# A change to a kernel

A Trainium2 kernel in raw Bass. Each change is traced through the code before it is run; then its result is given, and at the end why.

## The inputs

The reference program's inputs, by name, type and shape:

~~~text
x: float32 [6250, 128]
src: int32 [106250]
dst: int32 [106250]
edge_attr_128: float32 [106250, 128]
edge_weight: float32 [106250]
L0_gnn_W1: float32 [3, 128, 128]
L0_gnn_b1: float32 [3, 128]
L0_gnn_g1: float32 [3, 128]
L0_gnn_be1: float32 [3, 128]
L0_gnn_W2: float32 [3, 128, 128]
L0_gnn_b2: float32 [3, 128]
L0_gnn_gbn: float32 [2, 128]
L0_gnn_bbn: float32 [2, 128]
L1_gnn_W1: float32 [128, 128]
L1_gnn_b1: float32 [128]
L1_gnn_W2: float32 [128, 128]
L1_gnn_b2: float32 [128]
L2_gnn_W_l: float32 [128, 128]
L2_gnn_b_l: float32 [128]
L2_gnn_W_r: float32 [128, 128]
L2_gnn_gamma: float32 [128]
L2_gnn_beta: float32 [128]
L3_gnn_W_pool: float32 [128, 128]
L3_gnn_b_pool: float32 [128]
L3_gnn_W1_self: float32 [128, 128]
L3_gnn_W1_neigh: float32 [128, 128]
L3_gnn_b1: float32 [128]
L3_gnn_W2_self: float32 [128, 128]
L3_gnn_W2_neigh: float32 [128, 128]
L3_gnn_b2: float32 [128]
~~~

## The kernel

This version passes the check below. Parts that the changes do not touch are left out, as marked.

~~~python
import numpy as np
from contextlib import ExitStack
import concourse.bass as bass
from concourse import mybir
N = 6250
E = 106250
D = 128
GT = 8
G = 2 * -(-E // (2 * 128 * GT))
T = G * GT
EP = T * 128
GE = GT * 128
W = 128
NCOPY = 4
NR = N + 150
BLK = 625
NBLK = N // BLK
TN = 125
TPB = BLK // TN
YW = D + 1
BIG = 3.0e38
MAX_PASS = 4
BN_EPS = 1e-5
NORM_EPS = 1e-12
def build_program(nc, a, out):
    F32, I32, BF16 = mybir.dt.float32, mybir.dt.int32, mybir.dt.bfloat16
    ALU, ACT, AX = mybir.AluOpType, mybir.ActivationFunctionType, mybir.AxisListType
    ctx = ExitStack()
    with ctx:
        def sb(name, shape, dt=F32):
            return ctx.enter_context(nc.sbuf_tensor(name, shape, dt))
        def sem(name):
            return ctx.enter_context(nc.semaphore(name))
        table = nc.dram_tensor("table", [NR, D], F32).ap()
        ysum = [nc.dram_tensor(f"ysum{k}", [NR, YW], F32).ap() for k in range(NCOPY)]
        start_penalty = nc.dram_tensor("start_penalty", [G, GE], F32).ap()
        X = sb("X", [128, N])
        H = sb("H", [128, N + W])
        A = sb("A", [128, N + W])
        B = sb("B", [128, N])
        DEG = sb("DEG", [128, N + W])
        WS = H
        gbuf = [sb(f"gbuf{b}", [128, GT, D]) for b in range(2)]
        sel = [sb(f"sel{b}", [128, GT, W]) for b in range(2)]
        SS = [sb(f"SS{b}", [128, BLK]) for b in range(2)]
        ST = [sb(f"ST{b}", [128, TPB, D]) for b in range(2)]
        src_i = sb("src_i", [128, T + 2 * GT], I32)
# ... lines 48 to 55 left out
        ident = sb("ident", [128, 128])
# ... lines 57 to 65 left out
        cf = sb("cf", [128, 5])
# ... lines 67 to 70 left out
        wt = {n: weights[:, i, :] for i, n in enumerate(wnames)}
        vec = {n: vectors[:, i:i + 1] for i, n in enumerate(vnames)}
# ... lines 73 to 80 left out
        before = B[:, 0:GE].rearrange("p (k e) -> p k e", k=GT)
# ... lines 82 to 102 left out
        PS = ctx.enter_context(nc.psum_tensor("PS", [128, 4096], F32))
        blk_ps = [PS[:, 1024 * b:1024 * b + BLK] for b in range(2)]
        row_ps = [PS[:, 2048 + 1024 * b:2048 + 1024 * b + TPB * 128] for b in range(2)]
# ... lines 106 to 125 left out
        ysum_zeroed = sem("ysum_zeroed")
# ... lines 127 to 131 left out
        pass_clear = sem("pass_clear")
# ... lines 133 to 138 left out
        lin_src = sem("lin_src")
        lin_full = sem("lin_full")
        lin_taken = sem("lin_taken")
        aff_done = sem("aff_done")
# ... lines 143 to 146 left out
        ss_ready = sem("ss_ready")
        ss_kept = sem("ss_kept")
        rows_full = sem("rows_full")
        rows_staged = sem("rows_staged")
# ... lines 151 to 171 left out
        scattered = [sem(f"scattered{k}") for k in range(NCOPY)]
# ... lines 173 to 180 left out
        def cols(i, b):
            return bass.ds(i * (2 * BLK) + b * BLK, BLK)
        def tiles(i, b, ahead=0):
            return bass.ds(i * (2 * GT) + (b + ahead) * GT, GT)
        def bc(col, n):
            return col.to_broadcast([128, n])
        def rows_written(eng, n):
            for b in range(2):
                eng.wait_ge(rows_out[b], 16 * (NBLK // 2) * n)
# ... lines 190 to 206 left out
        def q_sel(q):
            return q * (G + 1) - (1 if q > MAX_PASS else 0)
        def gathered_value(q, i):
            return i * (16 * GT) + 16 * GT * (1 + q * (G // 2))
        def pe_sum(pe, q, extra=None):
# ... lines 212 to 226 left out
        def pe_max(pe, q):
            def weigh(i, b):
                pe.wait_ge(gathered[b], gathered_value(q, i))
                pe.wait_ge(diag_ready, i * 2 + (b + 1))
                pe.wait_ge(scanned, i * 2 + (b + 1))
                for k in range(GT):
                    last = nc.tensor.matmul(msg_ps[b][:, k * 128:(k + 1) * 128], gbuf[b][:, k, :],
                                            diag[:, k, :], start=True, stop=True)
                last.then_inc(msg_full, 1)
            def ends(i, b):
                pe.wait_ge(scanned, i * 2 + (b + 3))
                pe.wait_ge(rev_kept, i * 2 + (b + 1))
                for k in range(GT):
                    last = nc.tensor.transpose(rev_ps[:, k * 128:(k + 1) * 128],
                                               scan[b][:, k * 128:(k + 1) * 128], ident[:, :])
                last.then_inc(rev_full, 1)
                pe.wait_ge(rev_kept, i * 2 + (b + 2))
                pe.wait_ge(sel_ready, q_sel(q) + i * 2 + (b + 1))
                pe.wait_ge(placed, q * G + i * 2 + (b + 1))
                for k in range(GT):
                    last = nc.tensor.matmul(agg_ps[b], scan_rows[:, k, :], sel[b][:, k, :],
                                            start=(k == 0), stop=(k == GT - 1))
                last.then_inc(summed, 1)
            weigh(0, 0)
            with pe.Fori(0, G // 2 - 1) as i:
                weigh(i, 1)
                ends(i, 0)
                weigh(i + 1, 0)
                ends(i, 1)
            weigh(G // 2 - 1, 1)
            ends(G // 2 - 1, 0)
            ends(G // 2 - 1, 1)
            pe.wait_ge(placed, G * (q + 1) + 2)
        def act_max(act):
            def diagonals(i, b):
                act.wait_ge(msg_full, i * 2 + (b + 2))
                for k in range(GT):
                    last = nc.scalar.activation(diag[:, k, :], ident[:, :], ACT.Copy,
                                                scale=ew[:, bass.ds(i * (2 * GT) + (b * GT + k), 1)])
                last.then_inc(diag_ready, 1)
            def keep(i, b):
                act.wait_ge(rev_full, i * 2 + (b + 1))
                act.wait_ge(summed, MAX_PASS * G + i * 2 + (b + 2))
                nc.scalar.activation(scan_rows_flat, rev_ps, ACT.Copy).then_inc(rev_kept, 1)
            diagonals(0, 0)
            with act.Fori(0, G // 2 - 1) as i:
                diagonals(i, 1)
                keep(i, 0)
                diagonals(i + 1, 0)
                keep(i, 1)
            diagonals(G // 2 - 1, 1)
            keep(G // 2 - 1, 0)
            keep(G // 2 - 1, 1)
        def dve_max(dve, q, clears):
            fill_first(dve)
            dve_clear(dve)
            dve.wait_ge(pass_clear, clears)
            with dve.Fori(0, G // 2) as i:
                for b in range(2):
# ... lines 286 to 290 left out
                    nc.vector.tensor_tensor_scan(scan[b], pen[b], msg_ps[b], scan[1 - b][:, GE - 1:GE],
                                                 ALU.add, ALU.max).then_inc(scanned, 1)
                    fill_slots(dve, i, b, 2)
                    build_sel(dve, sel[b], at, is_end).then_inc(sel_ready, 1)
                    dve.wait_ge(summed, q * G + i * 2 + (b + 3))
                    dve.wait_ge(placed, q * G + i * 2 + (b + 2))
                    nc.vector.tensor_tensor(out=A[:, bass.ds(base, W)], in0=A[:, bass.ds(base, W)],
                                            in1=agg_ps[b], op=ALU.add).then_inc(placed, 1)
            dve.wait_ge(placed, 2 + G * (q + 1))
        def sp_max(sp):
            with sp.Fori(0, G // 2) as i:
                for b in range(2):
                    sp.wait_ge(scanned, i * 2 + (b + 1))
                    sp.dma_start(pen[b], start_penalty[bass.ds(i * 2 + b, 1), :].to_broadcast([128, GE])
                                 ).then_inc(pen_in[b], 16)
        def dve_clear(dve, extra=None):
            nc.vector.memset(A[:, :], 0.0).then_inc(pass_clear, 1)
            if extra is not None:
                nc.vector.memset(extra[:, :], 0.0).then_inc(pass_clear, 1)
        def fill_slots(dve, i, b, ahead):
            nc.vector.tensor_copy(idx_slot[b][:, :], src_i[:, tiles(i, b, ahead)]).then_inc(idx_ready, 1)
        def fill_first(dve):
            for b in range(2):
                nc.vector.tensor_copy(idx_slot[b][:, :], src_i[:, b * GT:(b + 1) * GT]).then_inc(idx_ready, 1)
        def build_sel(dve, where, at, scale=None):
            if scale is None:
                return nc.vector.tensor_tensor(
                    out=where[:, :, :], in0=iota[:, :].unsqueeze(1).to_broadcast([128, GT, W]),
                    in1=keyloc[:, at(0, GT)].unsqueeze(2).to_broadcast([128, GT, W]), op=ALU.is_equal)
            for k in range(GT):
                last = nc.vector.tensor_scalar(where[:, k, :], iota[:, :], keyloc[:, at(k, 1)],
                                               scale[:, at(k, 1)], ALU.is_equal, ALU.mult)
            return last
        def dve_sum(dve, q, extra=None, scale=None, extra_cols=None, clears=0):
            def one_group(i, b, ahead):
                g = b + ahead
                at = lambda k, n: bass.ds(i * (2 * GT) + (g * GT + k), n)
                if extra_cols is not None:
                    nc.vector.tensor_copy(col_slot[g % 2][:, :], extra_cols[:, at(0, GT)])
                build_sel(dve, sel[g % 2], at, scale).then_inc(sel_ready, 1)
            fill_first(dve)
            dve_clear(dve, extra)
            one_group(0, 0, 0)
            dve.wait_ge(pass_clear, clears)
            with dve.Fori(0, G // 2) as i:
                for b in range(2):
                    base = dve.value_load(base_i[0:1, bass.ds(i * 2 + b, 1)], min_val=0, max_val=N)
                    one_group(i, b, 1)
                    dve.wait_ge(summed, q * G + i * 2 + (b + 3))
                    fill_slots(dve, i, b, 2)
                    dve.wait_ge(placed, q * G + i * 2 + (b + 2))
                    last = nc.vector.tensor_tensor(out=A[:, bass.ds(base, W)], in0=A[:, bass.ds(base, W)],
                                                   in1=agg_ps[b], op=ALU.add)
                    if extra is not None:
                        last = nc.vector.tensor_tensor(out=extra[:, bass.ds(base, W)],
                                                       in0=extra[:, bass.ds(base, W)],
                                                       in1=extra_ps[b], op=ALU.add)
                    last.then_inc(placed, 1)
            dve.wait_ge(placed, 2 + G * (q + 1))
        def block_matmul(ps, left, src, i, b, start, stop):
            nc.tensor.matmul(ps[:, 0:512], left, src[:, bass.ds(i * (2 * BLK) + b * BLK, 512)],
                             start=start, stop=stop)
            return nc.tensor.matmul(ps[:, 512:BLK], left,
                                    src[:, bass.ds(i * (2 * BLK) + (b * BLK + 512), BLK - 512)],
                                    start=start, stop=stop)
        def pe_linear(pe, n, terms, after_src=None, free=None):
            with pe.Fori(0, NBLK // 2) as i:
                for b in range(2):
                    if after_src is not None:
                        pe.wait_ge(after_src[0], after_src[1] + i * 2 + (b + 1))
                    if free is not None:
                        pe.wait_ge(free[0], free[1])
                    pe.wait_ge(lin_taken, NBLK * n + i * 2 + (b + 1))
                    for j, (w, src) in enumerate(terms):
                        last = block_matmul(blk_ps[b], wt[w], src, i, b, j == 0, j == len(terms) - 1)
                    last.then_inc(lin_full, 1)
            pe.wait_ge(lin_taken, NBLK * (n + 1) + 2)
        def act_linear(act, n, func, bias, dst):
            with act.Fori(0, NBLK // 2) as i:
                for b in range(2):
                    act.wait_ge(lin_full, NBLK * n + i * 2 + (b + 1))
                    nc.scalar.activation(dst[:, cols(i, b)], blk_ps[b], func, bias=vec[bias]).then_inc(lin_taken, 1)
        def act_rows_of(act, r, src, after):
            with act.Fori(0, NBLK // 2) as i:
                for b in range(2):
                    act.wait_ge(after[0], after[1] + i * 2 + (b + 1))
                    act.wait_ge(rows_full, NBLK * r + i * 2 + (b + 1))
                    nc.scalar.activation(SS[b][:, :], src[:, cols(i, b)], ACT.Copy).then_inc(ss_ready, 1)
                    act_row(act, r, i, b)
        def act_affine(act, m, src, dst=None, ss=None):
            act.wait_ge(bn_coef, m + 1)
            def both(i):
                for b in range(2):
                    if ss is not None:
                        act.wait_ge(rows_full, NBLK * ss + i * 2 + (b + 1))
                        act.wait_ge(ss_kept, NBLK * ss + i * 2 + (b + 1))
                    ins = nc.scalar.activation(dst[:, cols(i, b)] if ss is None else SS[b][:, :],
                                               src[:, cols(i, b)], ACT.Relu, bias=cf[:, 4:5], scale=cf[:, 3:4])
                    if ss is None:
                        ins.then_inc(aff_done, 1)
                    else:
                        ins.then_inc(ss_ready, 1)
                        act_row(act, ss, i, b)
            first = 1 if ss == 0 else 0
            if first:
                both(0)
            with act.Fori(first, NBLK // 2) as i:
                both(i)
        def dve_stats(dve, n, s, src):
            with dve.Fori(0, NBLK // 2) as i:
                for b in range(2):
                    dve.wait_ge(lin_taken, NBLK * n + i * 2 + (b + 3))
                    for h, (lo, w) in enumerate(((0, 313), (313, 312))):
                        nc.vector.bn_stats(stats[:, bass.ds(i * 4 + (2 * b + h), 1), :].rearrange("p a s -> p (a s)"),
                                           src[:, bass.ds(i * (2 * BLK) + (b * BLK + lo), w)]
                                           ).then_inc(stats_done, 1)
        def dve_batchnorm(dve, m, gamma, beta):
            dve.wait_ge(stats_done, 2 * NBLK * (m + 1))
            nc.vector.bn_aggr(mv[:, :], stats[:, :, :].rearrange("p a s -> p (a s)")).then_inc(bn_var, 1)
            dve.wait_ge(bn_sd, m + 1)
            link(dve, nc.vector.reciprocal(cf[:, 1:2], cf[:, 0:1]))
            link(dve, nc.vector.tensor_tensor(out=cf[:, 3:4], in0=cf[:, 1:2], in1=vec[gamma], op=ALU.mult))
            link(dve, nc.vector.tensor_tensor(out=cf[:, 2:3], in0=cf[:, 3:4], in1=mv[:, 0:1], op=ALU.mult))
            nc.vector.tensor_tensor(out=cf[:, 4:5], in0=vec[beta], in1=cf[:, 2:3],
                                    op=ALU.subtract).then_inc(bn_coef, 1)
        def act_batchnorm(act, m):
            act.wait_ge(bn_var, m + 1)
            nc.scalar.activation(cf[:, 0:1], mv[:, 1:2], ACT.Sqrt, bias=eps_bn[:, :]).then_inc(bn_sd, 1)
        def pe_rows(pe, r):
            with pe.Fori(0, NBLK // 2) as i:
                for b in range(2):
                    pe.wait_ge(ss_ready, NBLK * r + i * 2 + (b + 1))
                    pe.wait_ge(rows_staged, NBLK * r + i * 2 + (b + 1))
                    for j in range(TPB):
                        last = nc.tensor.transpose(row_ps[b][0:TN, j * 128:(j + 1) * 128],
                                                   SS[b][:, j * TN:(j + 1) * TN], ident[:, :])
                    last.then_inc(rows_full, 1)
            pe.wait_ge(rows_staged, NBLK * (r + 1) + 2)
        def act_row(act, r, i, b):
            act.wait_ge(rows_full, NBLK * r + i * 2 + (b + 3))
            if r or not isinstance(i, int):
                act.wait_ge(rows_out[b], 16 * (NBLK // 2) * r + i * 16)
            nc.scalar.activation(ST[b][0:TN, :, :], row_ps[b][0:TN, :].rearrange("p (j f) -> p j f", j=TPB),
                                 ACT.Copy).then_inc(rows_staged, 1)
        def sp_rows(sp, r, where):
            with sp.Fori(0, NBLK // 2) as i:
                for b in range(2):
                    sp.wait_ge(rows_staged, NBLK * r + i * 2 + (b + 3))
                    sp.dma_start(where[cols(i, b), :].rearrange("(j p) f -> p j f", p=TN),
                                 ST[b][0:TN, :, :]).then_inc(rows_out[b], 16)
        def dve_center(dve, n, term, after=None):
            with dve.Fori(0, NBLK // 2) as i:
                for b in range(2):
                    if after is not None:
                        dve.wait_ge(after[0], after[1] + i * 2 + (b + 1))
                    nc.vector.tensor_tensor(out=X[:, cols(i, b)], in0=X[:, cols(i, b)],
                                            in1=term[:, cols(i, b)], op=ALU.add).then_inc(added, 1)
            with dve.Fori(0, NBLK // 2) as i:
                for b in range(2):
                    dve.wait_ge(mean_full, NBLK * n + i * 2 + (b + 1))
                    nc.vector.tensor_tensor(out=X[:, cols(i, b)], in0=X[:, cols(i, b)],
                                            in1=blk_ps[b], op=ALU.subtract).then_inc(centered, 1)
        def pe_center(pe, n):
            with pe.Fori(0, NBLK // 2) as i:
                for b in range(2):
                    pe.wait_ge(added, NBLK * n + i * 2 + (b + 1))
                    pe.wait_ge(centered, NBLK * n + i * 2 + (b + 1))
                    block_matmul(blk_ps[b], mean_m[:, :], X, i, b, True, True).then_inc(mean_full, 1)
            pe.wait_ge(centered, NBLK * (n + 1) + 2)
        def act_norm(act, n, src, sq, eps, after, keep=None, rows=None):
            with act.Fori(0, NBLK // 2) as i:
                for b in range(2):
                    act.wait_ge(after[0], after[1] + i * 2 + (b + 1))
                    nc.scalar.activation(sq[:, cols(i, b)], src[:, cols(i, b)], ACT.Square).then_inc(sq_ready, 1)
            with act.Fori(0, NBLK // 2) as i:
                for b in range(2):
                    act.wait_ge(norm_full, NBLK * n + i * 2 + (b + 1))
                    nc.scalar.activation(sq[:, cols(i, b)], blk_ps[b], ACT.Sqrt, bias=eps).then_inc(sd_ready, 1)
            if rows is not None:
                with act.Fori(0, NBLK // 2) as i:
                    for b in range(2):
                        act.wait_ge(ss_ready, NBLK * rows + i * 2 + (b + 1))
                        if keep is not None:
                            nc.scalar.activation(keep[:, cols(i, b)], SS[b][:, :], ACT.Copy).then_inc(ss_kept, 1)
                        act_row(act, rows, i, b)
        def pe_norm(pe, n, sq, left):
            with pe.Fori(0, NBLK // 2) as i:
                for b in range(2):
                    pe.wait_ge(sq_ready, NBLK * n + i * 2 + (b + 1))
                    pe.wait_ge(sd_ready, NBLK * n + i * 2 + (b + 1))
                    block_matmul(blk_ps[b], left[:, :], sq, i, b, True, True).then_inc(norm_full, 1)
            pe.wait_ge(sd_ready, NBLK * (n + 1) + 2)
        def dve_norm(dve, n, src, sq, floor=None, relu=False, dst=None, rows=None, kept=None):
            with dve.Fori(0, NBLK // 2) as i:
                for b in range(2):
# ... lines 486 to 495 left out
                    if rows is not None:
                        dve.wait_ge(rows_full, NBLK * rows + i * 2 + (b + 1))
                        if kept is not None:
                            dve.wait_ge(ss_kept, kept + i * 2 + (b + 1))
                    to = SS[b][:, :] if rows is not None else dst[:, cols(i, b)]
                    if relu:
                        ins = nc.vector.scalar_tensor_tensor(out=to, in0=src[:, cols(i, b)], scalar=0.0, in1=r,
                                                             op0=ALU.max, op1=ALU.mult)
                    else:
                        ins = nc.vector.tensor_tensor(out=to, in0=src[:, cols(i, b)], in1=r, op=ALU.mult)
                    ins.then_inc(ss_ready if rows is not None else scaled, 1)
            if rows is not None:
                dve.wait_ge(ss_ready, NBLK * (rows + 1))
        def dve_times(dve, dst, other, op, tell, after=None):
            with dve.Fori(0, NBLK // 2) as i:
                for b in range(2):
                    if after is not None:
                        dve.wait_ge(after[0], after[1] + i * 2 + (b + 1))
                    nc.vector.tensor_tensor(out=dst[:, cols(i, b)], in0=dst[:, cols(i, b)],
                                            in1=other[:, cols(i, b)], op=op).then_inc(tell, 1)
        def dve_keep(dve, r):
            with dve.Fori(0, NBLK // 2) as i:
                for b in range(2):
                    dve.wait_ge(ss_ready, NBLK * r + i * 2 + (b + 1))
                    nc.vector.tensor_copy(H[:, cols(i, b)], SS[b][:, :]).then_inc(ss_kept, 1)
        chained = [0]
        def link(dve, ins):
            chained[0] += 1
            ins.then_inc(dve_chain, 1)
            dve.wait_ge(dve_chain, chained[0])
        def dve_scatter(dve):
# ... lines 527 to 558 left out
        def pe_scatter(pe):
            def key_rows(b):
                for k in range(GT):
                    last = nc.tensor.matmul(keyrow_ps[:, k * 128:(k + 1) * 128], bc(col_slot[b][:, k:k + 1], 128),
                                            ident[:, :], start=True, stop=True)
                last.then_inc(kr_full, 1)
# ... lines 565 to 567 left out
            with pe.Fori(0, G // 2) as i:
                for b in range(2):
# ... lines 570 to 581 left out
                    for k in range(GT):
                        last = nc.tensor.matmul(v_ps[:, k, 0:YW], mcount[:, k, :], xwin[b], start=True, stop=True)
                    last.then_inc(v_full, 1)
            pe.wait_ge(v_kept, G + 1)
        def act_scatter(act):
            PER_COPY = 16 * GT // NCOPY
            def one_group(i, b):
                act.wait_ge(m_full, i * 2 + (b + 3))
                act.wait_ge(v_full, i * 2 + (b + 2))
                nc.scalar.activation(mcount, m_ps.rearrange("p (k e) -> p k e", k=GT), ACT.Copy).then_inc(m_kept, 1)
                act.wait_ge(v_full, i * 2 + (b + 3))
                if not isinstance(i, int):
                    for c in range(NCOPY):
                        act.wait_ge(scattered[c], i * (2 * PER_COPY) + PER_COPY * (b - 1))
                nc.scalar.activation(summed_rows[b], v_ps[:, :, 0:YW], ACT.Copy).then_inc(v_kept, 1)
            for b in range(2):
                one_group(0, b)
            with act.Fori(1, G // 2) as i:
                for b in range(2):
                    one_group(i, b)
        def pool_scatter(pool):
            added_to = [pool.alloc_register(f"added_to{c}") for c in range(NCOPY)]
            for c in range(NCOPY):
                pool.reg_mov(added_to[c], 16)
            def one_group(i, b):
                pool.wait_ge(row_idx, i * 2 + (b + 1))
                pool.wait_ge(v_kept, i * 2 + (b + 2))
                for k in range(GT):
                    c = k % NCOPY
                    if k >= NCOPY or b or not isinstance(i, int):
                        pool.wait_ge(scattered[c], pool.snap(added_to[c], min_val=16, max_val=16 * T))
                        pool.reg_add(added_to[c], added_to[c], 16)
                    nc.gpsimd.indirect_dma_start(
                        out=ysum[c], out_offset=bass.IndirectOffsetOnAxis(ap=idx_slot[b][:, k:k + 1], axis=0),
                        in_=summed_rows[b][:, k, :], in_offset=None, compute_op=ALU.add,
                    ).then_inc(scattered[c], 16)
            for b in range(2):
                one_group(0, b)
# ... lines 620 to 622 left out
        def sp_scatter(sp):
            with sp.Fori(0, G // 2) as i:
                for b in range(2):
                    base = sp.value_load(base_i[0:1, bass.ds(i * 2 + b, 1)], min_val=0, max_val=N)
                    sp.wait_ge(v_full, i * 2 + (b + 1))
                    sp.dma_start(xwin[b][:, 0:D], table[bass.ds(base, W), :]).then_inc(xwin_in[b], 16)
        def sp_readback(sp):
            sp.wait_ge(v_kept, G + 1)
            for c in range(NCOPY):
                sp.wait_ge(scattered[c], 16 * T // NCOPY)
            with sp.Fori(0, NBLK // 2) as i:
                for b in range(2):
                    sp.wait_ge(parts_used, i * 2 + (b + 1))
                    for k in range(NCOPY):
                        sp.dma_start(parts[b][:, k * TPB * YW:(k + 1) * TPB * YW].rearrange("p (j f) -> p j f", j=TPB),
                                     ysum[k][cols(i, b), :].rearrange("(j p) f -> p j f", p=TN)
                                     ).then_inc(parts_in[b], 16)
# ... lines 640 to 656 left out
        def pe_readback(pe):
            with pe.Fori(0, NBLK // 2) as i:
                for b in range(2):
                    pe.wait_ge(y_chain, i * 6 + (3 * b + 3))
                    pe.wait_ge(yT_kept, i * 2 + (b + 1))
                    for j in range(TPB):
                        last = nc.tensor.transpose(PS[:, 1024 * b + 128 * j:1024 * b + 128 * j + TN],
                                                   yrow[b][0:TN, j, :], ident[0:TN, 0:TN])
                    last.then_inc(yT_full, 1)
            pe.wait_ge(yT_kept, NBLK + 2)
        def act_readback(act):
            with act.Fori(0, NBLK // 2) as i:
                for b in range(2):
                    act.wait_ge(yT_full, i * 2 + (b + 3))
                    nc.scalar.activation(A[:, cols(i, b)].rearrange("p (j n) -> p j n", j=TPB),
                                         PS[:, 1024 * b:1024 * b + 128 * TPB].rearrange("p (j n) -> p j n", j=TPB)
                                         [:, :, 0:TN], ACT.Copy).then_inc(yT_kept, 1)
        def pool_general(pool, n, source):
            slots = pool.alloc_register(f"general_slots{n}")
            pool.reg_mov(slots, 3 * T * n + 3)
            with pool.Fori(0, T // 2) as i:
                for b in range(2):
                    pool.wait_ge(general_slots, pool.snap(slots, min_val=3, max_val=21 * T))
                    pool.reg_add(slots, slots, 3)
                    nc.gpsimd.indirect_dma_start(
                        out=gbuf[b][:, 0, :], out_offset=None, in_=source,
                        in_offset=bass.IndirectOffsetOnAxis(ap=idx_slot[b][:, 0:1], axis=0),
                    ).then_inc(gathered[b], 16)
        def pe_general(pe, n):
            with pe.Fori(0, T // 2) as i:
                for b in range(2):
                    pe.wait_ge(gathered[b], 16 * (T // 2) * n + i * 16 + 16)
                    nc.tensor.matmul(agg_ps[b], gbuf[b][:, 0, :], sel[b][:, 0, :], start=True, stop=True)
                    nc.tensor.matmul(extra_ps[b], bc(col_slot[b][:, 0:1], 128), ident[:, :],
                                     start=True, stop=True).then_inc(general_full, 1)
            pe.wait_ge(general_used, T * (n + 1))
        def dve_general(dve, n, keys, index, scale=None, extra=None, extra_cols=None, maximum=False):
            nc.vector.memset(A[:, :], -BIG if maximum else 0.0)
            if extra is not None:
                nc.vector.memset(extra[:, :], 0.0)
            dve.drain()
            with dve.Fori(0, T // 2) as i:
                for b in range(2):
                    t = bass.ds(i * 2 + b, 1)
                    nc.vector.tensor_copy(idx_slot[b][:, 0:1], index[:, t]).then_inc(general_slots, 1)
                    nc.vector.tensor_scalar(sel[b][:, 0, :], ident[:, :], ones[:, 0:1] if scale is None
                                            else scale[:, t], None, ALU.mult).then_inc(general_slots, 1)
                    nc.vector.tensor_copy(col_slot[b][:, 0:1], ones[:, 0:1] if extra_cols is None
                                          else extra_cols[:, t]).then_inc(general_slots, 1)
                    dve.wait_ge(general_full, T * n + i * 2 + (b + 1))
                    nc.vector.tensor_copy(tick[:, 3:4], tick[:, 2:3])
                    with dve.Fori(0, 128) as e:
                        key = dve.value_load(keys[0:1, bass.ds(i * 256 + e + b * 128, 1)], min_val=0, max_val=N)
                        col = bass.ds(key, 1)
                        nc.vector.tensor_tensor(out=A[:, col], in0=A[:, col], in1=agg_ps[b][:, bass.ds(e, 1)],
                                                op=ALU.max if maximum else ALU.add)
                        if extra is not None:
                            nc.vector.tensor_tensor(out=extra[:, col], in0=extra[:, col],
                                                    in1=extra_ps[b][:, bass.ds(e, 1)], op=ALU.add)
                        dve.drain()
                    dve.sem_inc(general_used, 1)
            if maximum:
                nc.vector.scalar_tensor_tensor(out=A[:, :], in0=A[:, :], scalar=-0.9 * BIG, in1=A[:, :],
                                               op0=ALU.is_gt, op1=ALU.mult)
                dve.drain()
        def either(eng, usual, general):
            with eng.If(flag[eng] == 0):
                usual()
            with eng.Else():
                general()
        def load_flag(eng):
            eng.wait_ge(flag_ready, 1)
            flag[eng] = eng.snap(eng.value_load(flag_i[0:1, 0:1], min_val=0, max_val=1))
        flag = {}
        @block.sync
        def _(sp):
            for dst, src in ((src_i[:, :], a["src_t"]), (ew[:, :], a["ew_t"]), (X[:, :], a["x_t"]), (weights[:, :, :], a["weights"]),
                             (vectors[:, :], a["vectors"]), (dst_i, a["dst_t"]), (next_i, a["dst_next_t"]),
                             (row_i, a["dst_rows"]), (prev_i, a["dst_prev_rows"]),
                             (key_i, a["src_key_t"])):
                sp.dma_start(dst, src).then_inc(loaded, 16)
            sp.wait_ge(setup_done, 1)
            sp.dma_start(start_penalty, row_pen).then_inc(pen_out, 16)
            sp.dma_start(table[N:NR, :].rearrange("(p r) f -> p (r f)", p=75), H[0:75, 0:2 * D]).then_inc(pen_out, 16)
            for k in range(NCOPY):
                zeroed = ysum[k].rearrange("a b -> (a b)").rearrange("(p c) -> p c", p=128)
                for c in range(5):
                    w = NR * YW // (128 * 5)
                    sp.dma_start(zeroed[:, c * w:(c + 1) * w], H[:, 0:w]).then_inc(ysum_zeroed, 16)
            sp.wait_ge(pen_out, 32)
            sp.wait_ge(ysum_zeroed, 16 * 5 * NCOPY)
            load_flag(sp)
            sp_rows(sp, 0, table)
            sp_rows(sp, 1, table)
            sp_rows(sp, 2, table)
            rows_written(sp, 3)
            with sp.If(flag[sp] == 0):
                sp_scatter(sp)
                sp_readback(sp)
            sp_rows(sp, 3, table)
            sp_rows(sp, 4, table)
            sp_rows(sp, 5, table)
            with sp.If(flag[sp] == 0):
                sp_max(sp)
            sp_rows(sp, 6, table)
            sp_rows(sp, 7, out)
            rows_written(sp, 8)
        @block.gpsimd
        def _(pool):
            nc.gpsimd.memset(ident[:, :], 1.0).then_inc(const_ready, 1)
            nc.gpsimd.memset(earlier[:, :], 1.0).then_inc(const_ready, 1)
            nc.gpsimd.iota(iota[:, :], pattern=[[1, W]], base=0, channel_multiplier=0,
                           allow_small_or_imprecise_dtypes=True).then_inc(const_ready, 1)
            nc.gpsimd.iota(trash[:, :], pattern=[[0, 1]], base=NR - 128, channel_multiplier=1,
                           allow_small_or_imprecise_dtypes=True).then_inc(const_ready, 1)
            pool.wait_ge(const_ready, 4)
            nc.gpsimd.affine_select(out=ident[:, :], in_=ident[:, :], compare_op=ALU.is_equal, fill=0.0, base=0,
                                    pattern=[[-1, 128]], channel_multiplier=1).then_inc(const_ready, 1)
            nc.gpsimd.affine_select(out=earlier[:, :], in_=earlier[:, :], compare_op=ALU.is_gt, fill=0.0, base=0,
                                    pattern=[[-1, 128]], channel_multiplier=1).then_inc(const_ready, 1)
            load_flag(pool)
            either(pool, lambda: pool_gather(pool, 0, a["x"]), lambda: pool_general(pool, 0, a["x"]))
            for q in (1, 2):
                rows_written(pool, q)
                either(pool, lambda: pool_gather(pool, q, table), lambda: pool_general(pool, q, table))
            rows_written(pool, 3)
            pool.wait_ge(ysum_zeroed, 16 * 5 * NCOPY)
            either(pool, lambda: pool_scatter(pool), lambda: pool_general(pool, 3, table))
            for q, r in ((3, 4), (4, 6), (5, 7)):
                rows_written(pool, r)
                either(pool, lambda: pool_gather(pool, q, table), lambda: pool_general(pool, q + 1, table))
        @block.scalar
        def _(act):
            act.wait_ge(pen_out, 32)
            act.wait_ge(ysum_zeroed, 16 * 5 * NCOPY)
            load_flag(act)
            for m in range(3):
                act_linear(act, 2 * m, ACT.Identity, f"L0_b1_{m}", dst=B)
                act_batchnorm(act, 2 * m)
                act_affine(act, 2 * m, B, dst=A)
                act_linear(act, 2 * m + 1, ACT.Identity, f"L0_b2_{m}", dst=B)
                if m < 2:
                    act_batchnorm(act, 2 * m + 1)
                    act_affine(act, 2 * m + 1, B, ss=m)
            act_norm(act, 0, B, A, zero_c[:, :], (lin_taken, 5 * NBLK + 2))
            act_norm(act, 1, X, A, eps_bn[:, :], (centered, 2), keep=X, rows=2)
            with act.If(flag[act] == 0):
                act_scatter(act)
                act_readback(act)
            act_linear(act, 6, ACT.Relu, "L1_b1", dst=B)
            act_linear(act, 7, ACT.Identity, "L1_b2", dst=A)
            act_norm(act, 2, X, B, eps_bn[:, :], (centered, NBLK + 2), keep=X, rows=3)
            act_linear(act, 8, ACT.Identity, "L2_b_l", dst=B)
            act_batchnorm(act, 5)
            act_affine(act, 5, B, dst=A)
            act_norm(act, 3, X, B, eps_bn[:, :], (centered, 2 * NBLK + 2), keep=X, rows=4)
            act_linear(act, 9, ACT.Relu, "L3_b_pool", dst=B)
            act_rows_of(act, 5, B, (lin_taken, 9 * NBLK + 2))
            with act.If(flag[act] == 0):
                act_max(act)
            act_linear(act, 10, ACT.Identity, "L3_b1", dst=B)
            act_norm(act, 4, B, A, zero_c[:, :], (lin_taken, 10 * NBLK + 2), keep=B, rows=6)
            act_linear(act, 11, ACT.Relu, "L3_b2", dst=A)
            act_norm(act, 5, X, B, eps_bn[:, :], (centered, 3 * NBLK + 2), rows=7)
        @block.vector
        def _(dve):
# ... lines 823 to 870 left out
            clears = 0
            for m in range(3):
                if m:
                    dve_keep(dve, m - 1)
                extra = DEG if m == 0 else None
                clears += 2 if m == 0 else 1
                either(dve, lambda: dve_sum(dve, m, extra=extra, clears=clears),
                       lambda: dve_general(dve, m, a["dst_flat"], src_i, extra=extra))
                if m == 0:
                    link(dve, nc.vector.tensor_scalar(DEG[:, :], DEG[:, :], 1.0, None, ALU.max))
                    link(dve, nc.vector.reciprocal(DEG[:, :], DEG[:, :]))
                dve_times(dve, A, X if m == 0 else H, ALU.add, lin_src)
                dve_stats(dve, 2 * m, 2 * m, B)
                dve_batchnorm(dve, 2 * m, f"L0_g1_{m}", f"L0_be1_{m}")
                if m < 2:
                    dve_stats(dve, 2 * m + 1, 2 * m + 1, B)
                    dve_batchnorm(dve, 2 * m + 1, f"L0_gbn_{m}", f"L0_bbn_{m}")
            dve_norm(dve, 0, B, A, floor=NORM_EPS, dst=B)
# ... lines 889 to 928 left out
        def _(pe):
            pe.wait_ge(const_ready, 6)
            pe.wait_ge(loaded, 16 * 10)
            pe.wait_ge(lohi_done, 1)
            nc.tensor.transpose(PS[0:G, 0:128], least, ident[:, :])
            nc.tensor.transpose(PS[0:G, 128:256], most, ident[:, :]).then_inc(lohi_ps, 1)
            pe.wait_ge(lohi_done, 2)
            nc.tensor.matmul(PS[:, 512:512 + G], lohi[0:G, 0:1].to_broadcast([G, 128]), ident[0:G, 0:G],
                             start=True, stop=True).then_inc(base_ps, 1)
            pe.wait_ge(lohi_done, 3)
            nc.tensor.matmul(PS[0:1, 1024:1025], lohi[0:G, 3:4], ones[0:G, 0:1],
                             start=True, stop=True).then_inc(flag_ps, 1)
            load_flag(pe)
            for m in range(3):
                either(pe, lambda: pe_sum(pe, m, extra="degree" if m == 0 else None), lambda: pe_general(pe, m))
                pe_linear(pe, 2 * m, [(f"L0_W1_{m}", A)], after_src=(lin_src, m * NBLK))
                pe_linear(pe, 2 * m + 1, [(f"L0_W2_{m}", A)], after_src=(aff_done, m * NBLK))
                if m < 2:
                    pe_rows(pe, m)
            pe_norm(pe, 0, A, ones)
            pe_center(pe, 0)
            pe_norm(pe, 1, A, mean_m)
            pe_rows(pe, 2)
            with pe.If(flag[pe] == 0):
                pe_scatter(pe)
                pe_readback(pe)
            with pe.Else():
                pe_general(pe, 3)
            pe_linear(pe, 6, [("L1_W1", A)], after_src=(yT_kept, 2))
            pe_linear(pe, 7, [("L1_W2", B)], after_src=(lin_taken, 6 * NBLK + 2))
            pe_center(pe, 1)
            pe_norm(pe, 2, B, mean_m)
            pe_rows(pe, 3)
            either(pe, lambda: pe_sum(pe, 3, extra="weight"), lambda: pe_general(pe, 4))
            pe_linear(pe, 8, [("L2_W_l", A), ("L2_W_r", X)], after_src=(lin_src, 3 * NBLK))
            pe_center(pe, 2)
            pe_norm(pe, 3, B, mean_m)
            pe_rows(pe, 4)
            pe_linear(pe, 9, [("L3_W_pool", X)], after_src=(ss_kept, 4 * NBLK + 2))
            pe_rows(pe, 5)
            either(pe, lambda: pe_max(pe, MAX_PASS), lambda: pe_general(pe, 5))
            pe_linear(pe, 10, [("L3_W1_self", X), ("L3_W1_neigh", A)], after_src=(lin_src, 5 * NBLK))
            pe_norm(pe, 4, A, ones)
            pe_rows(pe, 6)
            either(pe, lambda: pe_sum(pe, 5), lambda: pe_general(pe, 6))
            pe_linear(pe, 11, [("L3_W2_self", B), ("L3_W2_neigh", A)], after_src=(lin_src, 6 * NBLK))
            pe_center(pe, 3)
            pe_norm(pe, 5, B, mean_m)
            pe_rows(pe, 7)
WEIGHTS = {
# ... lines 979 to 986 left out
VECTORS = {
# ... lines 988 to 993 left out
def kernel(**inputs):
    import concourse.bacc as bacc
    from concourse.bass_utils import run_bass_kernel_spmd
    def edges(x, tiles, pad):
        flat = np.full(tiles * 128, pad, x.dtype)
        flat[:x.size] = x
        return np.ascontiguousarray(flat.reshape(tiles, 128).T)
    x, dst = np.asarray(inputs["x"]), np.asarray(inputs["dst"])
# ... lines 1002 to 1022 left out
    handles = {n: nc.dram_tensor(f"in_{n}", v.shape, mybir.dt.from_np(v.dtype), kind="ExternalInput").ap()
               for n, v in arrays.items()}
    out = nc.dram_tensor("out", (N, D), mybir.dt.float32, kind="ExternalOutput").ap()
# ... lines 1026 to 1028 left out
~~~

## The check

Each version is built for the chip and then run in the instruction-level simulator with its race detector on. The run must end, and the outputs must be finite and agree with the reference within bounds. A version can fail by a data race, a semaphore race, a deadlock, NaN or inf, wrong values, a read of memory that it has not written, or a refusal by the build. The simulator fills memory that was never written with NaN and refuses most reads of bytes that still belong to an earlier tile.

## Change 1, to the kernel above

~~~diff
--- before.py
+++ after.py
@@ -303,8 +303,12 @@
                     sp.wait_ge(scanned, i * 2 + (b + 1))
                     sp.dma_start(pen[b], start_penalty[bass.ds(i * 2 + b, 1), :].to_broadcast([128, GE])
                                  ).then_inc(pen_in[b], 16)
-        def dve_clear(dve, extra=None):
-            nc.vector.memset(A[:, :], 0.0).then_inc(pass_clear, 1)
+        def dve_clear(dve, extra=None, start=None):
+            if start is None:
+                nc.vector.memset(A[:, :], 0.0).then_inc(pass_clear, 1)
+            else:
+                nc.vector.tensor_copy(A[:, 0:N], start[:, 0:N])
+                nc.vector.memset(A[:, N:N + W], 0.0).then_inc(pass_clear, 1)
             if extra is not None:
                 nc.vector.memset(extra[:, :], 0.0).then_inc(pass_clear, 1)
         def fill_slots(dve, i, b, ahead):
@@ -321,7 +325,7 @@
                 last = nc.vector.tensor_scalar(where[:, k, :], iota[:, :], keyloc[:, at(k, 1)],
                                                scale[:, at(k, 1)], ALU.is_equal, ALU.mult)
             return last
-        def dve_sum(dve, q, extra=None, scale=None, extra_cols=None, clears=0):
+        def dve_sum(dve, q, extra=None, scale=None, extra_cols=None, clears=0, start=None):
             def one_group(i, b, ahead):
                 g = b + ahead
                 at = lambda k, n: bass.ds(i * (2 * GT) + (g * GT + k), n)
@@ -329,7 +333,7 @@
                     nc.vector.tensor_copy(col_slot[g % 2][:, :], extra_cols[:, at(0, GT)])
                 build_sel(dve, sel[g % 2], at, scale).then_inc(sel_ready, 1)
             fill_first(dve)
-            dve_clear(dve, extra)
+            dve_clear(dve, extra, start)
             one_group(0, 0, 0)
             dve.wait_ge(pass_clear, clears)
             with dve.Fori(0, G // 2) as i:
@@ -370,32 +374,49 @@
                 for b in range(2):
                     act.wait_ge(lin_full, NBLK * n + i * 2 + (b + 1))
                     nc.scalar.activation(dst[:, cols(i, b)], blk_ps[b], func, bias=vec[bias]).then_inc(lin_taken, 1)
-        def act_rows_of(act, r, src, after):
-            with act.Fori(0, NBLK // 2) as i:
-                for b in range(2):
-                    act.wait_ge(after[0], after[1] + i * 2 + (b + 1))
-                    act.wait_ge(rows_full, NBLK * r + i * 2 + (b + 1))
-                    nc.scalar.activation(SS[b][:, :], src[:, cols(i, b)], ACT.Copy).then_inc(ss_ready, 1)
-                    act_row(act, r, i, b)
+        def in_pairs(eng, block_of, row_of):
+            block_of(0, 0)
+            block_of(0, 1)
+            row_of(0, 0)
+            block_of(1, 0)
+            row_of(0, 1)
+            with eng.Fori(1, NBLK // 2 - 1) as i:
+                block_of(i, 1)
+                row_of(i, 0)
+                block_of(i + 1, 0)
+                row_of(i, 1)
+            block_of(NBLK // 2 - 1, 1)
+            row_of(NBLK // 2 - 1, 0)
+            row_of(NBLK // 2 - 1, 1)
+        def act_linear_rows(act, n, r, func, bias):
+            def block_of(i, b):
+                act.wait_ge(lin_full, NBLK * n + i * 2 + (b + 1))
+                act.wait_ge(rows_full, NBLK * r + i * 2 + (b + 1))
+                nc.scalar.activation(SS[b][:, :], blk_ps[b], func, bias=vec[bias]).then_inc(ss_ready, 1)
+            in_pairs(act, block_of, lambda i, b: act_row(act, r, i, b))
+            act.sem_inc(lin_taken, NBLK)
+        def pe_linear_rows(pe, n, r, w, src):
+            def block_of(i, b):
+                pe.wait_ge(ss_ready, NBLK * r - 1 + i * 2 + b)
+                block_matmul(blk_ps[b], wt[w], src, i, b, True, True).then_inc(lin_full, 1)
+            def row_of(i, b):
+                pe_row(pe, r, i, b)
+            in_pairs(pe, block_of, row_of)
+            pe.wait_ge(rows_staged, NBLK * (r + 1) + 2)
         def act_affine(act, m, src, dst=None, ss=None):
             act.wait_ge(bn_coef, m + 1)
-            def both(i):
-                for b in range(2):
-                    if ss is not None:
-                        act.wait_ge(rows_full, NBLK * ss + i * 2 + (b + 1))
-                        act.wait_ge(ss_kept, NBLK * ss + i * 2 + (b + 1))
-                    ins = nc.scalar.activation(dst[:, cols(i, b)] if ss is None else SS[b][:, :],
-                                               src[:, cols(i, b)], ACT.Relu, bias=cf[:, 4:5], scale=cf[:, 3:4])
-                    if ss is None:
-                        ins.then_inc(aff_done, 1)
-                    else:
-                        ins.then_inc(ss_ready, 1)
-                        act_row(act, ss, i, b)
-            first = 1 if ss == 0 else 0
-            if first:
-                both(0)
-            with act.Fori(first, NBLK // 2) as i:
-                both(i)
+            if ss is None:
+                with act.Fori(0, NBLK // 2) as i:
+                    for b in range(2):
+                        nc.scalar.activation(dst[:, cols(i, b)], src[:, cols(i, b)], ACT.Relu, bias=cf[:, 4:5],
+                                             scale=cf[:, 3:4]).then_inc(aff_done, 1)
+                return
+            def block_of(i, b):
+                act.wait_ge(rows_full, NBLK * ss + i * 2 + (b + 1))
+                act.wait_ge(ss_kept, NBLK * ss + i * 2 + (b + 1))
+                nc.scalar.activation(SS[b][:, :], src[:, cols(i, b)], ACT.Relu, bias=cf[:, 4:5],
+                                     scale=cf[:, 3:4]).then_inc(ss_ready, 1)
+            in_pairs(act, block_of, lambda i, b: act_row(act, ss, i, b))
         def dve_stats(dve, n, s, src):
             with dve.Fori(0, NBLK // 2) as i:
                 for b in range(2):
@@ -416,15 +437,17 @@
         def act_batchnorm(act, m):
             act.wait_ge(bn_var, m + 1)
             nc.scalar.activation(cf[:, 0:1], mv[:, 1:2], ACT.Sqrt, bias=eps_bn[:, :]).then_inc(bn_sd, 1)
+        def pe_row(pe, r, i, b):
+            pe.wait_ge(ss_ready, NBLK * r + i * 2 + (b + 1))
+            pe.wait_ge(rows_staged, NBLK * r + i * 2 + (b + 1))
+            for j in range(TPB):
+                last = nc.tensor.transpose(row_ps[b][0:TN, j * 128:(j + 1) * 128],
+                                           SS[b][:, j * TN:(j + 1) * TN], ident[:, :])
+            last.then_inc(rows_full, 1)
         def pe_rows(pe, r):
             with pe.Fori(0, NBLK // 2) as i:
                 for b in range(2):
-                    pe.wait_ge(ss_ready, NBLK * r + i * 2 + (b + 1))
-                    pe.wait_ge(rows_staged, NBLK * r + i * 2 + (b + 1))
-                    for j in range(TPB):
-                        last = nc.tensor.transpose(row_ps[b][0:TN, j * 128:(j + 1) * 128],
-                                                   SS[b][:, j * TN:(j + 1) * TN], ident[:, :])
-                    last.then_inc(rows_full, 1)
+                    pe_row(pe, r, i, b)
             pe.wait_ge(rows_staged, NBLK * (r + 1) + 2)
         def act_row(act, r, i, b):
             act.wait_ge(rows_full, NBLK * r + i * 2 + (b + 3))
@@ -604,12 +627,14 @@
             for c in range(NCOPY):
                 pool.reg_mov(added_to[c], 16)
             def one_group(i, b):
+                first = pool.snap(added_to[0], min_val=16, max_val=16 * T)
                 pool.wait_ge(row_idx, i * 2 + (b + 1))
                 pool.wait_ge(v_kept, i * 2 + (b + 2))
                 for k in range(GT):
                     c = k % NCOPY
                     if k >= NCOPY or b or not isinstance(i, int):
-                        pool.wait_ge(scattered[c], pool.snap(added_to[c], min_val=16, max_val=16 * T))
+                        pool.wait_ge(scattered[c], pool.snap(added_to[c], min_val=16, max_val=16 * T)
+                                     if k else first)
                         pool.reg_add(added_to[c], added_to[c], 16)
                     nc.gpsimd.indirect_dma_start(
                         out=ysum[c], out_offset=bass.IndirectOffsetOnAxis(ap=idx_slot[b][:, k:k + 1], axis=0),
@@ -690,8 +715,12 @@
                     nc.tensor.matmul(extra_ps[b], bc(col_slot[b][:, 0:1], 128), ident[:, :],
                                      start=True, stop=True).then_inc(general_full, 1)
             pe.wait_ge(general_used, T * (n + 1))
-        def dve_general(dve, n, keys, index, scale=None, extra=None, extra_cols=None, maximum=False):
+        def dve_general(dve, n, keys, index, scale=None, extra=None, extra_cols=None, maximum=False,
+                        start=None):
             nc.vector.memset(A[:, :], -BIG if maximum else 0.0)
+            if start is not None:
+                dve.drain()
+                nc.vector.tensor_copy(A[:, 0:N], start[:, 0:N])
             if extra is not None:
                 nc.vector.memset(extra[:, :], 0.0)
             dve.drain()
@@ -810,8 +839,7 @@
             act_batchnorm(act, 5)
             act_affine(act, 5, B, dst=A)
             act_norm(act, 3, X, B, eps_bn[:, :], (centered, 2 * NBLK + 2), keep=X, rows=4)
-            act_linear(act, 9, ACT.Relu, "L3_b_pool", dst=B)
-            act_rows_of(act, 5, B, (lin_taken, 9 * NBLK + 2))
+            act_linear_rows(act, 9, 5, ACT.Relu, "L3_b_pool")
             with act.If(flag[act] == 0):
                 act_max(act)
             act_linear(act, 10, ACT.Identity, "L3_b1", dst=B)
@@ -874,12 +902,13 @@
                     dve_keep(dve, m - 1)
                 extra = DEG if m == 0 else None
                 clears += 2 if m == 0 else 1
-                either(dve, lambda: dve_sum(dve, m, extra=extra, clears=clears),
-                       lambda: dve_general(dve, m, a["dst_flat"], src_i, extra=extra))
+                h = H if m else X
+                either(dve, lambda: dve_sum(dve, m, extra=extra, clears=clears, start=h),
+                       lambda: dve_general(dve, m, a["dst_flat"], src_i, extra=extra, start=h))
                 if m == 0:
                     link(dve, nc.vector.tensor_scalar(DEG[:, :], DEG[:, :], 1.0, None, ALU.max))
                     link(dve, nc.vector.reciprocal(DEG[:, :], DEG[:, :]))
-                dve_times(dve, A, X if m == 0 else H, ALU.add, lin_src)
+                dve.sem_inc(lin_src, NBLK)
                 dve_stats(dve, 2 * m, 2 * m, B)
                 dve_batchnorm(dve, 2 * m, f"L0_g1_{m}", f"L0_be1_{m}")
                 if m < 2:
@@ -964,8 +993,8 @@
             pe_center(pe, 2)
             pe_norm(pe, 3, B, mean_m)
             pe_rows(pe, 4)
-            pe_linear(pe, 9, [("L3_W_pool", X)], after_src=(ss_kept, 4 * NBLK + 2))
-            pe_rows(pe, 5)
+            pe.wait_ge(ss_kept, 5 * NBLK + 2)
+            pe_linear_rows(pe, 9, 5, "L3_W_pool", X)
             either(pe, lambda: pe_max(pe, MAX_PASS), lambda: pe_general(pe, 5))
             pe_linear(pe, 10, [("L3_W1_self", X), ("L3_W1_neigh", A)], after_src=(lin_src, 5 * NBLK))
             pe_norm(pe, 4, A, ones)
~~~

### Trace

1. Hunks, in order.
   - `dve_clear` gains `start`. It copies `start[:, 0:N]` into `A[:, 0:N]` with no increment, then memsets the tail of A with `pass_clear`.
   - `dve_sum` passes `start` through.
   - `act_rows_of` goes. `in_pairs`, `act_linear_rows` and `pe_linear_rows` come in, touching `blk_ps`, `SS`, `ST`, `ss_ready`, `rows_full`, `lin_full` and `lin_taken`.
   - `act_affine` with `ss` now runs through `in_pairs`, touching `SS`, `ST`, `ss_kept` and `rows_out`.
   - `pe_row` is factored out of `pe_rows`.
   - `pool_scatter` takes a snap called `first`.
   - `dve_general` gains `start`, behind a drain.
   - The call sites change: layer 9 is fused with rows 5, `dve_times` becomes `dve.sem_inc(lin_src, NBLK)`, and PE waits `ss_kept` at `5 * NBLK + 2`.

2. `pass_clear` count. For m=0 the tail memset and the DEG memset give 2, and `clears` is 2. For m=1 there is one more, 3, as `clears` says. The copy has no increment of its own. It precedes the counted memset on the vector queue, which the Trainium skill describes as strict FIFO, and copy and memset write disjoint columns. The unchanged `dve_sum` with `extra` also counts only its second add, although its A add needs ordering too. The count closes.

3. Who wrote `start` before the copy? For m=0 it is X, loaded by DMA; the vector engine's opening lines, including any wait on `loaded`, are left out. For m=1 and m=2 it is H, written by `dve_keep` on the same engine:
   `nc.vector.tensor_copy(H[:, cols(i, b)], SS[b][:, :]).then_inc(ss_kept, 1)`.
   The wait on `ss_ready` for block 9 implies `ss_kept` of block 7, because ACT waits `ss_kept` before refilling SS. Blocks 8 and 9 have no such wait. After them come only the two `idx_slot` copies of `fill_first`, then the read of all of H. Formerly H was read by `dve_times`, after the waits on `pass_clear` and `placed`. The Trainium skill says the drain alone does not make a same-engine read after write safe, and also that one intervening vector op removed the stale read it measured. A detector that wants a semaphore would report blocks 8 and 9. This stays a likely fault, not a settled one.

4. `in_pairs` trips, with `NBLK // 2` = 5. Before the loop: block 0, block 1, row 0, block 2, row 1. Loop i=1..3: i=1 gives block 3, row 2, block 4, row 3; i=3 gives block 7, row 6, block 8, row 7. The tail gives block 9, row 8, row 9. Every block and row occurs once, and the tail calls carry the Python integer i=4.

5. Layer 9 on PE and ACT, r=5. PE block k waits `ss_ready` at 49 + k. `pe_row` shows that `ss_ready` counts from 0, so block 2 waits 51, which is ACT's block 0 having read `blk_ps[0]`. ACT block 2 waits `rows_full` at 53, which is row 0 transposed (the count starts 2 ahead, as `act_row`'s `b + 3` shows). Does the pairing hang? PE runs b0, b1, r0, b2, r1; r0 needs `ss_ready` 51, available after ACT b0. ACT's b0, b1, r0 needs `rows_full` 53, from PE r0. ACT b2 needs `lin_full` 93, from PE b2, which follows r0. The last ones, block 9 at `ss_ready` 58 and row 9 at 60, follow the same pattern. No cycle. `blk_ps` takes banks 0-1 and 2-3, `row_ps` banks 4-5 and 6-7, so ACT's reads and PE's writes of one pair are separated by these counts.

6. `act.sem_inc(lin_taken, NBLK)` may fire while the last ST copy is in flight. It guards `blk_ps`, whose last reader is ACT block 9; row 9's `rows_full` wait already implies that reader completed. The next `pe_linear(pe, 10, ...)` waits 101 and 102, and the total becomes 102. This closes. `ss_kept` at 52 is two initial counts plus 20 from `dve_keep` and 30 from three `act_norm` calls, so X is whole.

7. `act_affine` with `ss=0` goes through the same `in_pairs`, and `act_row` contains:
   `if r or not isinstance(i, int):`
   `act.wait_ge(rows_out[b], 16 * (NBLK // 2) * r + i * 16)`.
   The exemption was meant for a peeled i=0, where ST has no earlier reader. The old code peeled only `both(0)` and ran i=1..4 in a `Fori`, so trip 4 waited 64. Is the new tail exempt by mistake? `row_of(NBLK // 2 - 1, 0)` passes i=4, an int, with r=0. The condition is false, and the wait on 64 is not emitted for row 8 or row 9.

8. Does something else order ST? Row 6 (i=3, b=0) waits `rows_out[0]` at 48, covering DMAs of blocks 0, 2 and 4. It writes `ST[0]` and increments `rows_staged`; SP then starts `sp.dma_start(where[cols(i, b), :]..., ST[b][0:TN, :, :])` for block 6, the fourth on that semaphore. ACT row 8 waits only `rows_full` at 11, PE's row 8 transpose. That transpose waits `ss_ready` 9 and `rows_staged` 9, both coming from compute on ACT, not from a DMA. ACT then overwrites `ST[0]` while block 6's DMA may still read it. Row 9 does the same to `ST[1]` against block 7. The wait that ordered these is gone, and no other line replaces it.

9. For ss=1 and r=5, `r` is nonzero, so row 8 waits 80 + 64 = 144 for ss=1. Those pass. The fault is confined to r=0, in the first layer.

10. Remaining places. `first` snaps `added_to[0]` before any add in that group, so k=0 waits for the same value as before. `dve_general` drains between the memset and the copy. `dve.sem_inc(lin_src, NBLK)` follows `dve.wait_ge(placed, 2 + G * (q + 1))`, so A is complete before PE sees 10 more; the general path ends each trip with a drain. Adding neighbours onto A that starts at h equals the former sum plus h.

11. Weighing. The skipped `rows_out` wait leaves the ACT write of ST unordered with the SP DMA's read on every schedule, early in the run. The unguarded H read in step 3 comes later and is of the same kind. Values might come out right if the DMA is quick, but the race detector should report the overlap first. The forecast is a data race on ST in rows 0.

Verdict before the run: it fails with a data race (chance of passing: 4 in 100).

### Result

The version failed with a data race.

~~~text
RaceCondition: Single-core race (core 0)
WRITE(ST0) without proper synchronization with prior op READ(ST0) that updates rows_out0 to 64, but this WRITE only waited on rows_out0 >= 48. The prior op is SDMA packets on HWDGE queue of SP (qSPDynamicHW) engines 0,1,2,3,4 (#38 on engine 0).
Prior Instruction I-113 :  SP DMACopy out=[dt.float32@table_set:R[SP_tmp_111][[128, 125], [16000, 5], [1, 128]], R64[SP_bcreg1_lo:SP_bcreg1_hi]] in=[dt.float32@ST0_set:[[640, 125], [128, 5], [1, 128]], R64[SP_bcreg1_lo:SP_bcreg1_hi]] queue=qSPDynamicHW mode=Copy oob_is_err=True cce_op=AluOpType.bypass single_packet=False ant_dge_precooked=True  update:S[rows_out0]+=16
Current Instruction I-1509 : ACT Activation wait:S[rows_full]>=11 out=[dt.float32@ST0_set:[[640, 125], [1, 640]]] in=[dt.float32@PS_set+2048:[[4096, 125], [1, 640]], 0, 1, 0] func=ActivationFunctionType.Copy  update:S[rows_staged]++1
~~~

## Trying a fix

Steps 7 and 8 found it: I-1509 is row 8 (`rows_full` 11), I-113 is block 6's DMA reaching 64; 48 is row 6's wait. Only `i == 0` may skip it, so `act_row` changes. Step 3's H read likewise lacks order; `dve_keep` now waits.

~~~diff
--- before.py
+++ after.py
@@ -452,5 +452,5 @@
         def act_row(act, r, i, b):
             act.wait_ge(rows_full, NBLK * r + i * 2 + (b + 3))
-            if r or not isinstance(i, int):
+            if r or not isinstance(i, int) or i:
                 act.wait_ge(rows_out[b], 16 * (NBLK // 2) * r + i * 16)
             nc.scalar.activation(ST[b][0:TN, :, :], row_ps[b][0:TN, :].rearrange("p (j f) -> p j f", j=TPB),
@@ -542,4 +542,5 @@
                     dve.wait_ge(ss_ready, NBLK * r + i * 2 + (b + 1))
                     nc.vector.tensor_copy(H[:, cols(i, b)], SS[b][:, :]).then_inc(ss_kept, 1)
+            dve.wait_ge(ss_kept, NBLK * (r + 1) + 2)
         chained = [0]
         def link(dve, ins):
~~~

Rows 8 and 9 of r=0 now wait for 64 on `rows_out`, which the DMAs of blocks 6 and 7 supply before ACT writes ST; no later DMA is needed, so no cycle arises. The wait in `dve_keep` asks for 12 and then 22, which two likely initial counts plus its own ten copies per call reach. The main risk is another fault that the early stop hid, perhaps around the fused layer 9. Chance of passing: 82 in 100.

The patched version passed the check.

The run confirms that restoring the wait clears the `ST0` report, and that 12 and 22 on `ss_kept` are reached; the patched version was not run on a chip. `or i` cures the ST fault and gives up no part of the change. The wait in `dve_keep` was not tested alone, so its need is not proven.

## Why change 1 failed

The rule is that a staging buffer may be refilled by compute, as ACT refills ST, only after the last DMA's read of it is known to be over, and only a first use has no such reader. It comes from the code and the message; the Trainium skill's DMA page agrees that a DMA is done only at the full semaphore count. Before the change `both(0)` was the only peeled trip, so the last one ran in the `Fori` and waited. Without that wait a chip could store overwritten rows in `table`; not run.

The trace in hindsight. The forecast was right. Steps 7 and 8 decided it, and they hold.

Step 3's second suspicion, the copy from H after blocks 8 and 9, is not settled: the first run reported only the `ST0` race, and the patched version passed with a wait in front of that read. No run had the ST wait without the one in `dve_keep`. For X, step 3 rested on left-out opening lines of the vector engine, as it said.

To carry over. When a loop is peeled at its end, check every `isinstance(i, int)` exemption meant for the first trip: the last trip is then an integer too, and may lose the wait that frees its staging buffer.
